# A change to a kernel

A Trainium2 kernel in Tile. Each change is traced through the code before it is run; then its result is given, and at the end why.

## The inputs

The reference program's inputs, by name, type and shape:

~~~text
L0_attn_u: float32 [8, 512, 256]
L0_attn_in_proj_w: float32 [1552, 256]
L0_attn_conv_w: float32 [1024, 1, 4]
L0_attn_conv_b: float32 [1024]
L0_attn_dt_bias: float32 [8]
L0_attn_A_log: float32 [8]
L0_attn_D: float32 [8]
L0_attn_fc_D_w: float32 [8, 512]
L0_attn_norm_w: float32 [512]
L0_attn_out_proj_w: float32 [256, 512]
L0_ffn_Wr: float32 [256, 8]
L0_ffn_br: float32 [8]
L0_ffn_W1: float32 [8, 256, 1024]
L0_ffn_b1: float32 [8, 1024]
L0_ffn_W2: float32 [8, 1024, 256]
L0_ffn_b2: float32 [8, 256]
L1_attn_Wq: float32 [256, 256]
L1_attn_Wk: float32 [256, 256]
L1_attn_Wv: float32 [256, 256]
L1_attn_Wo: float32 [256, 256]
L1_attn_W_down_kv: float32 [256, 64]
L1_attn_W_up_k: float32 [64, 256]
L1_attn_W_up_v: float32 [64, 256]
L1_ffn_router_w: float32 [8, 256]
L1_ffn_router_b: float32 [8]
L1_ffn_experts_inter: float32 [7, 256, 1024]
L1_ffn_experts_out: float32 [7, 1024, 256]
~~~

## The kernel

This version passes the check below. Parts that the changes do not touch are left out, as marked.

~~~python
import itertools
from contextlib import ExitStack
import concourse.bass as bass
import concourse.tile as tile
from concourse import mybir
from concourse._compat import with_exitstack
from concourse.masks import make_identity
FP = mybir.dt.float32
I32 = mybir.dt.int32
AF = mybir.ActivationFunctionType
ALU = mybir.AluOpType
AX = mybir.AxisListType
PSUM = bass.MemoryType.PSUM
DRAM = bass.MemoryType.DRAM
P = 128
B, S, DM = 8, 512, 256
NT = B * S
NTILE = NT // P
TPB = S // P
KC = DM // P
EPS = 1e-5
DI, NH, HD, DS = 512, 8, 64, 128
HP2 = P // 2
HC = DI // P
NXBC = 8
NE, FF = 8, 1024
# ... lines 27 to 33 left out
AH, AD, DL = 16, 16, 64
VW = AH * (AD + 1) + 16
# ... lines 36 to 40 left out
def bc(ap, axis, shape):
    return ap.unsqueeze(axis).to_broadcast(shape)
@with_exitstack
def tile_kernel(ctx: ExitStack, tc: tile.TileContext, t, out: bass.AP):
    nc = tc.nc
    V, A, G, T, Y = nc.vector, nc.scalar, nc.gpsimd, nc.tensor, nc.sync
    const = ctx.enter_context(tc.tile_pool(name="const", bufs=1))
    dram = ctx.enter_context(tc.tile_pool(name="dram", bufs=1, space=DRAM))
    def ctile(name, shape, dtype=FP, pool=None):
        return (pool or const).tile(shape, dtype, name=name, tag=name)
    def load(name, shape, pool=None):
        w = ctile("w_" + name, shape, pool=pool)
        Y.dma_start(out=w, in_=t[name])
# ... lines 54 to 60 left out
        G.affine_select(out=m, in_=ones, pattern=[[step, P]], compare_op=op, fill=0.0, base=0, channel_multiplier=cm)
# ... lines 62 to 67 left out
    G.iota(pidx, pattern=[[0, 1]], base=0, channel_multiplier=1, allow_small_or_imprecise_dtypes=True)
    iota_e = ctile("iota_e", [P, NE])
    G.iota(iota_e, pattern=[[1, NE]], base=-NE, channel_multiplier=0, allow_small_or_imprecise_dtypes=True)
    iota_t = ctile("iota_t", [P, NTILE])
    G.iota(iota_t, pattern=[[P, NTILE]], base=0, channel_multiplier=0, allow_small_or_imprecise_dtypes=True)
    iota_p = ctile("iota_p", [P, P])
    G.iota(iota_p, pattern=[[1, P]], base=0, channel_multiplier=0, allow_small_or_imprecise_dtypes=True)
    nowhere = ctile("nowhere", [P, 1])
    G.iota(nowhere, pattern=[[0, 1]], base=NT + 1, channel_multiplier=1, allow_small_or_imprecise_dtypes=True)
# ... lines 77 to 80 left out
    x1 = dram.tile([NT, DM], FP, name="x1", tag="x1")
    xtd = dram.tile([B, P, KC, S], FP, name="xtd", tag="xtd")
    exd = dram.tile([4, P, P], FP, name="exd", tag="exd")
    EDGE = P // NH
    fdd = dram.tile([B, NH, S], FP, name="fdd", tag="fdd")
    xn1 = dram.tile([NT + P, DM], FP, name="xn1", tag="xn1")
    def rows_of(src, b):
        return src[b * S : (b + 1) * S, :].rearrange("(c p) d -> p c d", p=P)
# ... lines 89 to 96 left out
        for _ in range(3):
# ... lines 98 to 103 left out
        shape = [P, n, NE]
# ... lines 105 to 118 left out
        shape = [P, n, NE]
# ... lines 120 to 128 left out
    def ranks(pool, bank, mask, hold):
        t = mask.shape[1]
        shape = [P, t, NE]
        flat = mask.rearrange("p t e -> p (t e)")
        both = bank("both", [P, 2, t * NE])
        T.matmul(both[:, 0, :], row_lt, flat, start=True, stop=True)
        T.matmul(both[:, 1, :], ones, flat, start=True, stop=True)
        held = hold([P, 2, t * NE])
# ... lines 137 to 166 left out
    def entries(pool, blocks, lo, hi, pair):
# ... lines 168 to 171 left out
        V.tensor_tensor(of, bc(hi, 2, [P, n, blocks]), bc(iota_p[:, :blocks], 1, [P, n, blocks]), ALU.is_equal)
        what = pool.tile([P, n, blocks, 2], FP, name="en_w", tag="en_w", bufs=2)
        V.tensor_tensor(what, bc(of, 3, [P, n, blocks, 2]), bc(pair, 2, [P, n, blocks, 2]), ALU.mult)
        return row_of, what
    def enter(to, entry, first, last):
        row_of, what = entry
        n = row_of.shape[1]
        for i in range(n):
            T.matmul(
                to.rearrange("p b k -> p (b k)"), row_of[:, i, :], what[:, i].rearrange("p b k -> p (b k)"),
                start=(first and i == 0), stop=(last and i == n - 1),
# ... lines 183 to 189 left out
    def project(xT, lat, flat, rows, vd, bank):
# ... lines 191 to 199 left out
        def store(keep):
            while len(ready) > keep:
                to, of = ready.pop(0)
                Y.dma_start(out=to, in_=of)
        for o in range(KC):
# ... lines 205 to 210 left out
            ready.append((rows["q"][o * P : (o + 1) * P, :], fl))
            yield
        for i, r in SIDES:
# ... lines 214 to 219 left out
            ready.append((rows["k"].rearrange("(o p) s -> p o s", p=P)[:, :, i * HS : (i + 1) * HS], fl))
            yield
        for i, r in SIDES:
# ... lines 223 to 230 left out
            ready.append((vd[:, 2 * i : 2 * i + 2], vt0[:, 2 * i : 2 * i + 2]))
            yield
        store(0)
    def with_ones(vt):
        G.memset(vt[:, :, : AH * (AD + 1)].rearrange("p t (h e) -> p t h e", e=AD + 1)[:, :, :, AD:], 1.0)
        G.memset(vt[:, :, AH * (AD + 1) :], 0.0)
# ... lines 237 to 242 stand in the diff
    m2 = l0.enter_context(tc.tile_pool(name="m2", bufs=2, reuse_waits="tile"))
    mp = l0.enter_context(tc.tile_pool(name="mp", bufs=1, space=PSUM, reuse_waits="tile"))
    r0 = ExitStack()
    r0p = r0.enter_context(tc.tile_pool(name="r0", bufs=2, reuse_waits="tile"))
    r0b = r0.enter_context(tc.tile_pool(name="r0b", bufs=1, reuse_waits="tile"))
# ... lines 248 to 254 stand in the diff
            Y.dma_start(
                out=us[-1][:, k * TPB : (k + 1) * TPB, :], in_=rows_of(t["u"], order[2 * len(us) - 2 + k])
            )
    ask()
    w_small = load("w_small", [P, KC, 2 * NH + NE], l0c)
    ask(), ask(), ask()
    dt_bias = load("dt_bias", [P, 2 * NH], l0c)
    a_log = load("a_log", [P, 2 * NH], l0c)
    br = load("br", [P, NE], l0c)
    conv_w = load("conv_w", [P, NXBC, 4], l0c)
    conv_b = load("conv_b", [P, NXBC], l0c)
    d_rep = load("d_rep", [P, HC], l0c)
    d_col = load("d_col", [NH, 1], l0c)
# ... lines 268 to 277 stand in the diff
    for d in range(2):
        for q in range(2):
            r = slice(q * HP2, (q + 1) * HP2)
            G.tensor_copy(TRI[d][r, :], MSK[d][r, r])
    pick = ctile("pick", [P, NH], pool=l0c)
    V.tensor_copy(pick, ident[:, :NH])
    for k in range(1, HC):
        V.tensor_tensor(pick, pick, ident[:, 32 * k : 32 * k + NH], ALU.add)
    D3 = [P, NTILE, 2 * NH]
    f2 = "p t e -> p (t e)"
    dt = l0c.tile(D3, FP, name="dt", tag="dt")
    da = l0c.tile([P, 2, NTILE, NH], FP, name="da", tag="da")
    table0 = l0c.tile([P, NBLK, 2], FP, name="table0", tag="table0")
    number0 = l0c.tile([P, NBLK], I32, name="number0", tag="number0")
    ea = l0c.tile([P, 2 * NH], FP, name="ea", tag="ea")
    w_idx = l0c.tile([P, NBLK], I32, name="w_idx", tag="w_idx")
    dec_tok = l0c.tile([P, 2, NTILE, NH], FP, name="dec_tok", tag="dec_tok")
    mid = l0c.tile([P, NTILE, NH], FP, name="mid", tag="mid")
    dec_all = l0c.tile([P, 2, NTILE, NH], FP, name="dec_all", tag="dec_all")
    def bank(name, shape, tag="gen"):
        return mp.tile(shape, FP, name=name, tag=("e", "s")[tag] if isinstance(tag, int) else tag, bufs=2)
    def row(name):
        return m2.tile([P, S], FP, name=name, tag="row", bufs=8)
    proj = r0b.tile([P, NTILE, 2 * NH + NE], FP, name="proj0", tag="proj0")
    def rows_in():
        G2 = 2 * TPB
        Y.dma_start(out=last_rows_of(xn0), in_=bc(zero, 1, [P, 4, DM // 4]))
        xTs, turned, summed = {}, [], []
        def finish(n):
            for _ in range(n):
                if summed:
                    for b, pp in summed.pop(0):
                        V.tensor_copy(proj[:, b * TPB : (b + 1) * TPB, :], pp)
                if turned:
                    both, halves = turned.pop(0)
# ... lines 313 to 315 left out
                    for b in both:
                        pp = bank("pp", [P, TPB, 2 * NH + NE], 1)
                        for c in range(TPB):
                            for k in range(KC):
                                T.matmul(
                                    pp[:, c, :], xTs[b][:, k, c * P : (c + 1) * P], w_small[:, k, :],
                                    start=(k == 0), stop=(k == KC - 1),
                                )
                        pps.append((b, pp))
                        if b > 1:
                            Y.dma_start(out=xtd[b], in_=xTs[b])
                    summed.append(pps)
        for u, b0 in zip(us, order[::2]):
            both = (b0, b0 + 1)
# ... lines 330 to 369 left out
        A.activation(u, u, AF.Exp, scale=-1.0)
# ... lines 371 to 388 left out
    def route0():
# ... lines 390 to 409 left out
        end = big.tile([P, NE], FP, name="end", tag="end")
# ... lines 411 to 422 left out
        for i in range(0, NTILE + n, n):
            at = slice(i, i + n)
# ... lines 425 to 433 left out
        G.iota(iota_b, pattern=[[1, NBLK]], base=0, channel_multiplier=0, allow_small_or_imprecise_dtypes=True)
# ... lines 435 to 467 left out
        Y.dma_start(out=exd.rearrange("g p l -> p g l"), in_=e8)
# ... lines 469 to 471 left out
    with ExitStack() as es:
        p1, p2, psum = m1, m2, mp
# ... lines 474 to 493 left out
        held = {}
        def blocks():
            nonlocal e2
            r0.close()
            e2 = es.enter_context(tc.tile_pool(name="e2", bufs=2, side="right", reuse_waits="tile"))
# ... lines 499 to 507 left out
            def put(yo, number):
                one = G.indirect_dma_start(
# ... lines 510 to 521 left out
            for j in range(NBLK):
                xdT, (w1, w2) = nxt, (held.pop((name, j)) for name in ("w1", "w2"))
                b12 = w2[:, FC * DM :]
                yo = e2.tile([P, DM], FP, name="yo", tag="yo")
                A.mul(yo, b12[:, FC:], table0[:, j, 1:2])
                hT = [e2.tile([P, FC // 2, P], FP, name="hT", tag="hT", bufs=2) for _ in range(2)]
# ... lines 528 to 551 left out
                yp = bank("y_ps", [P, DM], "e")
                for f in range(FC):
                    T.matmul(
                        yp, hT[f // 4][:, f % 4, :], w2[:, f * DM : (f + 1) * DM], start=(f == 0), stop=(f == FC - 1)
# ... lines 556 to 566 left out
        def late():
            asked, normed = {}, {}
            shape = [P, TPB]
            def ask(b):
                asked[b] = tl.tile([P, TPB, DM], FP, name="xr", tag="xr", bufs=3)
                Y.dma_start(out=asked[b], in_=rows_of(x1, b))
            def add(b):
                G.dma_start(out=asked[b], in_=rows_of(yt0, b), accum_op=ALU.add)
            def norm(b):
                while batch_done <= b:
                    yield
                while b >= 3 and b - 3 not in turned:
                    yield
                if b == B - 1:
                    x = final
                else:
                    if b not in asked:
                        ask(b)
                        yield
                        yield
                        add(b)
                        yield
# ... lines 589 to 595 stand in the diff
                    V.bn_stats(st, x[:, c, :])
                    V.bn_aggr(mv[:, c, :], st)
                if b + 1 < B - 1 and batch_done > b + 1 and (b < 2 or b - 2 in turned):
                    ask(b + 1)
                yield
# ... lines 601 to 610 left out
                for c in range(TPB):
                    A.activation(
                        x[:, c, :], x[:, c, :], AF.Identity, bias=nm[:, c : c + 1], scale=rs[:, c : c + 1]
                    )
                yield
                Y.dma_start(out=rows_of(xn1, b), in_=x)
                yield
                normed[b] = x
            def turn(b):
                while b not in normed:
# ... lines 621 to 629 left out
                turned.add(b)
                pp = late_bank("pp1", [P, TPB, NE])
                for c in range(TPB):
                    for k in range(KC):
                        T.matmul(
# ... lines 635 to 641 stand in the diff
                rows = rows_qk()
                vd = dram.tile([P, TPB, VW], FP, name="vd", tag="vd", bufs=B)
                yield from project(
                    xT, lat, lambda n: tl.tile([P, S], FP, name=n + "c", tag="qkc", bufs=3), rows, vd, late_bank
                )
                kept[b] = (rows, vd)
            known = set()
            def route(lo, hi):
                while hi - 1 not in known:
# ... lines 651 to 654 left out
                with tc.tile_pool(name=f"rt{lo}", bufs=1, side="right", reuse_waits="tile") as pool:
# ... lines 656 to 658 left out
                    m1, oh1 = first_max(pool, pr, "a")
# ... lines 660 to 663 left out
                    m2, oh2 = first_max(pool, mask, "b")
                    yield
                    for k, (m, oh) in enumerate(((m1, oh1), (m2, oh2))):
                        pos = pool.tile([P, n], FP, name="pos", tag="pos")
                        V.tensor_scalar(pos, m, 0.0, None, ALU.is_gt)
                        V.tensor_tensor(oh, oh, bc(pos, 2, shape), ALU.mult)
# ... lines 670 to 677 left out
                    V.tensor_tensor(rank, rank, bc(carry, 1, shape), ALU.add)
                    V.tensor_tensor(carry, carry, count, ALU.add)
                    V.tensor_scalar(mask, rank, float(CAP), None, ALU.is_lt)
                    G.memset(mask[:, :, NE1 : NE1 + 1], 0.0)
                    V.tensor_tensor(rank, rank, bc(base, 1, shape), ALU.add)
                    for k, oh in enumerate((oh1, oh2)):
                        yield
                        V.tensor_tensor(oh, oh, mask, ALU.mult)
                        at = slots_of(pool, oh, rank, "k")
                        V.tensor_scalar(at, at, float(FAR), None, ALU.add)
                        locate(pool, at, place[:, 0, tiles, k], place[:, 1, tiles, k])
                with tc.tile_pool(name=f"en{lo}", bufs=1, side="right", reuse_waits="tile") as pool:
                    ready = []
                    for b in range(lo, hi + 1):
                        yield
                        ahead = []
                        for h in range(2):
                            if b < hi:
                                at = slice(b * TPB + 2 * h, b * TPB + 2 * h + 2)
                                ahead.append(entries(
                                    pool, NSLOT1 // P, place[:, 0, at].rearrange("p t k -> p (t k)"),
                                    place[:, 1, at].rearrange("p t k -> p (t k)"),
                                    pairs[:, at].rearrange("p t k e -> p (t k) e"),
# ... lines 701 to 710 left out
            both = [itertools.chain.from_iterable(norm(b) for b in range(B))]
# ... lines 712 to 718 left out
        def second_weights():
            nonlocal l1c, tl, w_r, rb, w_q, w_uk, w_uv, w_kv, band, slots, place, pairs, carry, base, proj1, noop, vt0
            es.close()
            l1c = ctx.enter_context(tc.tile_pool(name="l1c", bufs=1, side="right", reuse_waits="tile"))
            tl = tls.enter_context(tc.tile_pool(name="tl", bufs=1, side="right", reuse_waits="tile"))
# ... lines 724 to 752 left out
            both = tl.tile([P, 2, KC, DM], FP, name="w_kt", tag="xr", bufs=3)
# ... lines 754 to 766 left out
            for k in range(KC):
                for o in range(KC):
                    T.matmul(
                        wp[:, k, :], both[:, 0, o, k * P : (k + 1) * P], w_dn[:, o, :],
# ... lines 771 to 780 left out
        class Batch:
            def __init__(self, b):
                self.b = b
            def load(self):
                self.xT = p2.tile([P, KC, S], FP, name="xT", tag="xT")
                Y.dma_start(out=self.xT, in_=xtd[self.b])
# ... lines 787 to 793 left out
            def conv(self, q, out_):
                pj = self.project(HC + q)
                cv = row("cv")
                A.activation(cv, pj, AF.Identity, bias=conv_b[:, q : q + 1], scale=conv_w[:, q, 3:4])
                def taps():
# ... lines 799 to 802 left out
                    th = row("th")
# ... lines 804 to 806 left out
            def x_part(self, q):
                if q == 0:
                    self.x = p1.tile([P, HC, S], FP, name="x", tag="x")
                return self.conv(q, self.x[:, q, :])
            def bc_part(self, q):
                if q == 0:
                    self.bc = p2.tile([P, NXBC - HC, S], FP, name="bc", tag="bc")
                return self.conv(HC + q, self.bc[:, q, :])
            def skip(self):
                fp = bank("fp", [P, S])
                for k in range(HC):
                    T.matmul(fp[32 * k : 32 * k + 32, :], fcd[:, k, :], self.x[:, k, :], start=True, stop=True)
                four = row("four")
                A.copy(four, fp)
                def rest():
                    fs = bank("fs", [NH, S])
                    T.matmul(fs, pick, four, start=True, stop=True)
                    fd = row("fd")
                    A.activation(fd[:NH, :], fs, AF.Identity, bias=d_col)
                    Y.dma_start(out=fdd[self.b], in_=fd[:NH, :])
                return rest
            def ask(self, k):
                if k == 0:
                    self.fr = {}
                self.fr[k] = p2.tile([P, S], FP, name="fr", tag="fr")
                for i in range(2):
                    Y.dma_start(
# ... lines 834 to 840 stand in the diff
                    if k + 2 < HC:
                        self.ask(k + 2)
                def second(k):
                    y, x = self.yT[:, k, :], self.x[:, k, :]
                    for to, of in ((slice(1, S), slice(0, S - 1)), (slice(0, S - 1), slice(1, S))):
                        V.scalar_tensor_tensor(y[:, to], x[:, of], d_rep[:, k : k + 1], y[:, to], ALU.mult, ALU.add)
                return chain([(p, k) for k in range(HC) for p in (first, second)])
            def tokens(self, c):
# ... lines 849 to 852 left out
                for k in range(HC):
                    T.transpose(xp[:, k * P : (k + 1) * P], self.x[:, k, cols], ident)
                xt = row("xt")
                A.copy(xt, xp)
                for d in range(2):
                    xdt = self.xdt[c, d] = p2.tile([P, DI], FP, name="xdt", tag="xdt", bufs=8)
                    G.tensor_tensor(heads(xdt), heads(xt), bc(dt[:, i, d * NH : (d + 1) * NH], 2, HP), ALU.mult)
                def b_part():
                    bp = bank("bp", [P, 2, P])
                    need = [d for d in range(2) if c != (TPB - 1, 0)[d]]
                    for d in need:
                        T.transpose(bp[:, d, :], self.bc[:, 2 * d, cols], ident)
                    bt = self.b_tok[c] = p2.tile([P, 2, P], FP, name="b_tok", tag="b_tok", bufs=5)
                    A.copy(bt[:, need[0] : need[-1] + 1, :], bp[:, need[0] : need[-1] + 1, :])
# ... lines 867 to 879 stand in the diff
                        G.dma_start(out=self.u, in_=rows_of(yt0, self.b), accum_op=ALU.add)
                    y = self.yT[:, k, :]
                    V.scalar_tensor_tensor(y, y, 0.5, self.z[:, k, :], ALU.mult, ALU.mult)
                    A.activation(self.z[:, k, :], y, AF.Square)
                return chain([(part, k) for k in range(HC)])
            def squares(self):
                ps = bank("ss", [P, S])
                for k in range(HC):
                    T.matmul(ps[32 * k : 32 * k + 32, :], ones[:, :32], self.z[:, k, :], start=True, stop=True)
                self.ss = row("ssr")
                A.copy(self.ss, ps)
            def scale(self):
                ps = bank("sm", [P, TPB])
                for c in range(TPB):
                    T.matmul(ps[:, c : c + 1], self.ss[:, c * P : (c + 1) * P], share, start=True, stop=True)
                shape = [P, TPB]
                ms = p2.tile(shape, FP, name="ms", tag="ms")
                def mean():
                    V.tensor_scalar(ms, ps, EPS, None, ALU.add)
                    self.rs = rsqrt(p2, ms, shape)
                return mean
            def output(self, c):
                op = bank("op", [P, DM])
                for k in range(HC):
                    T.matmul(
                        op, self.yT[:, k, c * P : (c + 1) * P], w_out[:, k, :], start=(k == 0), stop=(k == HC - 1)
                    )
                def add():
# ... lines 908 to 915 stand in the diff
                self.b, self.step, self.d = n // 8, n % 8 // 2, n % 2
                self.c = TPB - 1 - self.step if self.d else self.step
                self.i = self.b * TPB + self.c
                self.cols = slice(self.c * P, (self.c + 1) * P)
                self.first, self.last = self.step == 0, self.step == TPB - 1
            def prepare(self):
                d = self.d
                self.au = p1.tile(HH, FP, name="au", tag="au")
                G.tensor_tensor(self.au, bc(da[:, d, self.i, :], 2, HH), bc(TRI[d], 1, HH), ALU.mult)
                if not self.first:
                    self.ex = p2.tile([P, HC, P], FP, name="ex", tag="ex", bufs=3)
                    at = self.i % EDGE * NH
                    for i in range(2):
                        Y.dma_start(
                            out=self.ex[HD * i : HD * (i + 1), :, :],
                            in_=bc(exd[2 * d + self.i // EDGE, at + i : at + NH : 2, :], 0, [HD, HC, P]),
                        )
            def segments(self):
                seg = psum.tile([P, 2, NH, HP2], FP, name="seg", tag="seg", bufs=1)
# ... lines 935 to 940 left out
                self.mt = p2.tile(H3, FP, name="mt", tag="mt")
# ... lines 942 to 950 left out
            def pairs(self, batch):
                self.bt = batch
                self.cT = batch.bc[:, 1 + 2 * self.d, self.cols]
                cb = bank("cb", [P, P], "s")
                T.matmul(cb, batch.bc[:, 2 * self.d, self.cols], self.cT, start=True, stop=True)
                self.cbm = p2.tile([P, P], FP, name="cbm", tag="cbm")
                V.tensor_tensor(self.cbm, cb, MSK[self.d], ALU.mult)
                self.xdt = batch.xdt[self.c, self.d]
                if not self.last:
                    self.xdd = p2.tile([P, DI], FP, name="xdd", tag="xdd")
                    G.tensor_tensor(
                        heads(self.xdd), heads(self.xdt), bc(dec_tok[:, self.d, self.i, :], 2, HP), ALU.mult
                    )
            def weigh(self):
                V.tensor_tensor(self.mt, self.mt, bc(self.cbm, 1, H3), ALU.mult)
            def inside(self):
                yd = bank("yd", [P, HC, P], "s")
# ... lines 968 to 977 left out
                self.yv = self.bt.yT[:, :, self.c * P + sh + lo : self.c * P + sh + hi]
# ... lines 979 to 1006 left out
        pending = []
        def slot(work=None):
            new = work() if work else None
            pending[:] = [more for more in [p() for p in pending] if callable(more)]
            if callable(new):
                pending.append(new)
        e2 = None
        with tc.manual_schedule(engines=ENGINES):
            rows, rest, sizes = itertools.chain(route0(), blocks()), late(), step_sizes()
# ... lines 1016 to 1042 left out
            def others(n):
# ... lines 1044 to 1054 left out
                elif j == 2:
                    put(past, "scale"), put(next_, "x_part", 2), put(next_, "x_part", 3)
                elif j == 3:
                    put(past, "output", 0), put(next_, "bc_part", 0), put(past, "output", 1)
                elif j == 4:
                    put(past, "output", 2), put(next_, "skip"), put(past, "output", 3)
# ... lines 1061 to 1064 left out
                else:
                    if b + 2 < B:
# ... lines 1067 to 1069 left out
            def fill(n):
                for _ in range(n):
                    if next(rows, "end") == "end":
                        next(rest, None)
            for n in range(N):
                batch_done = n // 8 - (n % 8 < 5)
# ... lines 1076 to 1081 left out
                def turn():
                    slot(work.pop(0) if work else None)
# ... lines 1084 to 1088 left out
                if n % 8 == 5 and next_:
                    pending.append(beginning)
                fill(1)
# ... lines 1092 to 1097 left out
                fill(1)
# ... lines 1099 to 1101 left out
                fill(1)
# ... lines 1103 to 1106 left out
                fill(1)
                while work:
                    turn()
                if n % 8 < 2 or n >= N - 12:
                    fill(1)
                if n % 8 == 4 and next_:
                    next_.ask(0), next_.ask(1)
                if n == 2:
                    Y.dma_start(out=w_out, in_=t["w_out"])
                if n == 3:
                    for k in range(HC):
# ... lines 1118 to 1149 stand in the diff
            for c in range(2):
                at = e * TPB + half * 2 + c
                G.indirect_dma_start(
                    out=xd[:, c, :], out_offset=None, in_=xn1,
                    in_offset=bass.IndirectOffsetOnAxis(ap=number1[:, at : at + 1], axis=0),
# ... lines 1155 to 1157 left out
        def expert_w1(e):
            w1 = e1.tile([P, KC, FF], FP, name="e_w1", tag="e_w1")
            Y.dma_start(out=w1, in_=t["ei"][e])
            return w1
        def experts():
            nonlocal number1
# ... lines 1164 to 1169 left out
            for e in range(NE1):
                w2 = e1.tile([P, FC, DM], FP, name="e_w2", tag="e_w2")
                Y.dma_start(out=w2, in_=t["eo"][e])
                for half in range(2):
# ... lines 1174 to 1193 left out
                    yo = e2.tile([P, 2, DM], FP, name="e_yo", tag="e_yo")
                    for c in range(2):
                        yp = bank("e_yp", [P, DM])
# ... lines 1197 to 1202 left out
                        at = e * TPB + half * 2 + c
                        A.mul(yo[:, c, :], yp, slots[:, at, 1:2])
                        G.indirect_dma_start(
                            out=x1, out_offset=bass.IndirectOffsetOnAxis(ap=number1[:, at : at + 1], axis=0),
                            in_=yo[:, c, :], in_offset=None, bounds_check=NT - 1, oob_is_err=False,
                            compute_op=ALU.add,
                        )
# ... lines 1210 to 1216 stand in the diff
                    if by:
                        by.dma_start(out=to, in_=of)
                    else:
                        loads.append((to, of))
                got.append(wide)
        loads = []
        def load_some(k):
            for to, of in loads[:k]:
                Y.dma_start(out=to, in_=of)
# ... lines 1226 to 1232 stand in the diff
            return got
        def columns(tq):
            tq = tq.rearrange("p g (i r) -> p (g i) r", r=32)
            sm = p2.tile([P, 8], FP, name="smq", tag="smq")
            V.reciprocal(sm, tq[:, :, AD])
            oq = p2.tile([P, 8, AD], FP, name="oq", tag="oq")
            V.tensor_tensor(oq, tq[:, :, :AD], bc(sm, 2, [P, 8, AD]), ALU.mult)
            return oq.rearrange("p h d -> p (h d)")
        def first_heads(oT, os):
            for c in range(TPB):
                at = slice(c * P, (c + 1) * P)
                tq = bank("tq", [P, 2, P])
                for k in range(2):
                    T.transpose(tq[:, k, :], os[k][:, at], ident)
# ... lines 1247 to 1251 left out
                A.copy(oT[:, 0, at], tp)
                yield
        class Ending:
            def __init__(self, b, c, op, held):
                self.i, self.c, self.op, self.oT, self.os = b * TPB + c, c, op, held[0], held[3]
                self.at = slice(c * P, (c + 1) * P)
            def out(self):
                self.last = p2.tile([P, P], FP, name="osq", tag="osq")
                A.copy(self.last, self.op[:, self.at])
            def divide(self):
                tq = psum.tile([P, 2, P], FP, name="tq", tag="s_ps", bufs=4)
                T.transpose(tq[:, 0, :], self.os[:, self.at], ident)
                T.transpose(tq[:, 1, :], self.last, ident)
                self.oq = columns(tq)
            def back(self):
                tp = psum.tile([P, P], FP, name="tb", tag="s_ps", bufs=4)
                T.transpose(tp, self.oq, ident)
                A.copy(self.oT[:, 1, self.at], tp)
            def project(self):
# ... lines 1271 to 1292 stand in the diff
            while B - 2 not in finished:
# ... lines 1294 to 1300 stand in the diff
                self.q, self.k, self.v = inputs["q"][g], inputs["k"][g], inputs["v"]
            def scores(self):
                cols = slice(self.c * P, (self.c + 1) * P)
                at = S - P - self.c * P
                sp = [psum.tile([P, S], FP, name="s_ps", tag="s_ps", bufs=4) for _ in range(4)]
# ... lines 1306 to 1314 stand in the diff
                    V.tensor_tensor_reduce(
                        out=self.p[i], in0=self.p[i], in1=band[:, at : at + S], scale=1.0,
                        scalar=-3.0e38, op0=ALU.mult, op1=ALU.max, accum_out=mx[:, i : i + 1],
                    )
                V.tensor_scalar(self.ng, mx, -1.0, None, ALU.mult)
            def exps(self, heads):
                for i in heads:
                    A.activation(self.p[i], self.p[i], AF.Exp, bias=self.ng[:, i : i + 1])
# ... lines 1323 to 1329 stand in the diff
            def values(self, pT, op):
                half = self.c // 2
                for k in range(TPB):
                    for i in range(4):
                        h = 4 * self.g + i
                        T.matmul(
                            op[32 * i : 32 * i + 32, half * 2 * P : (half + 1) * 2 * P],
                            self.v[:, k, h * (AD + 1) : h * (AD + 1) + 32], pT[i][:, k, :],
                            start=(k == 0), stop=(k == TPB - 1),
                        )
# ... lines 1340 to 1346 stand in the diff
                    urgent.insert(0, first_heads(held[0], held[1:]))
                return
            os = p1.tile([P, S], FP, name="os", tag="row", bufs=2)
            A.copy(os, op)
            Y.dma_start(out=od[g].rearrange("i r s -> (i r) s"), in_=os)
            yield
            if g % 2 == 0:
# ... lines 1354 to 1360 stand in the diff
                Y.dma_start(out=oT[64 * gg : 64 * gg + 64, j, :], in_=od[2 * j + gg, :, :AD, :])
                Y.dma_start(
                    out=sm[64 * gg : 64 * gg + 64, :],
                    in_=od[2 * j + gg, :, AD, :].rearrange("i (p f) -> i p f", f=32),
# ... lines 1365 to 1367 left out
            Y.dma_start(out=rd[8 * j : 8 * j + 8, :].rearrange("h (p f) -> (h p) f", f=32), in_=sm)
            rb = p1.tile([P, S], FP, name="rb", tag="row", bufs=2)
            Y.dma_start(out=rb, in_=bc(rd[8 * j : 8 * j + 8, :], 1, [8, AD, S]))
            yield
            yield
            V.tensor_tensor(oT[:, j, :], oT[:, j, :], rb, ALU.mult)
            yield
            if g == 3:
# ... lines 1376 to 1384 stand in the diff
            urgent, idle, chains = [], [], []
            WORK = NE1 * 2 * (1 + FC + 2 * FC // 2)
            LAST = 117
            spent = 0
            def due():
                return WORK * (n - ready - 2) / (LAST - ready - 2)
            rows, work, ready, e1, number1 = combine(), None, None, None, None
            half_done = []
            late_left = True
# ... lines 1394 to 1401 stand in the diff
                    try:
                        spent += queue[0] is work
                        if next(queue[0]):
                            half_done[:] = queue[:1]
                        else:
                            half_done.clear()
                        return True
                    except StopIteration:
                        queue.pop(0)
                if late_left:
                    last_rows(1)
                return late_left
            def more():
                if spent == WORK:
                    next(rows, None)
            def follow():
                nonlocal work, ready, e1, e2
                if late_left:
                    pass
                elif ready is None:
                    ready = n
                    tls.close()
                    e1 = es.enter_context(tc.tile_pool(name="f1", bufs=1, side="right", reuse_waits="tile"))
                    e2 = es.enter_context(tc.tile_pool(name="f2", bufs=2, side="right", reuse_waits="tile"))
                    work = experts()
                    next(work)
# ... lines 1428 to 1434 stand in the diff
            done = []
            tails = []
            for n in range(N + 3):
                if n < N:
                    b, g, c = steps[n]
                    if (g, c) == (2, 0) and b + 1 < B:
                        got = inputs_of(b + 1)
                    if (g, c) == (1, 0) and b < B - 1:
                        own_rows(b)
# ... lines 1444 to 1450 stand in the diff
                        od = dram.tile([4, 4, 32, S], FP, name="od", tag="od", bufs=2)
                        rd = dram.tile([AH, S], FP, name="rd", tag="rd", bufs=2)
                        scratch = (od, rd, [])
                    now = Step(b, g, c, now_in)
                    now.scratch = scratch
                    done.append(now)
                    now.scores()
                load_some(6)
                if n == N + 1:
                    for one in tails:
                        one.back()
                for chain in list(chains):
                    if next(chain, "end") == "end":
# ... lines 1464 to 1476 stand in the diff
                    elif s.c == TPB - 1:
                        chains.append(divide(s.b, s.g, s_op, *s.scratch))
                        next(chains[-1], None)
                if begun and (pair or m < 2 or n < N // 2):
# ... lines 1481 to 1487 stand in the diff
                if 0 <= m < N:
                    done[m].transpose(s_pT, (2, 3))
                if begun:
                    fill()
                if 1 <= n <= N:
                    done[n - 1].exps((0, 1))
                if begun:
                    fill() or more()
# ... lines 1496 to 1498 left out
                if n == N:
                    for one in tails:
                        one.out()
                    for one in tails:
                        one.divide()
            for _ in rows:
                pass
            for one in tails[2:]:
                one.out()
            for one in tails[:2]:
                one.project()
            for part in ("divide", "back", "project"):
                for one in tails[2:]:
                    getattr(one, part)()
            while fill() or chains:
                for chain in list(chains):
                    if next(chain, "end") == "end":
                        chains.remove(chain)
            for _ in rows:
                pass
def layout(i):
    import numpy as np
    def rows(w):
# ... lines 1522 to 1528 left out
    a = {
        "u": i["L0_attn_u"].reshape(NT, DM),
        "w_in": rows(w_in[:, :n_in]),
        "w_small": rows(np.concatenate([w_in[:, n_in:], i["L0_ffn_Wr"]], axis=1)),
        "w_out": rows(i["L0_attn_out_proj_w"].T),
        "norm_w": cols(i["L0_attn_norm_w"]),
        "conv_w": rows(i["L0_attn_conv_w"].reshape(-1, 4)),
# ... lines 1536 to 1538 left out
        "fcd": rows(np.pad(i["L0_attn_fc_D_w"].T, ((0, 0), (0, 32 - NH)))),
# ... lines 1540 to 1543 left out
        "w2": np.concatenate([
            i["L0_ffn_W2"].reshape(NE, FC, P, DM).transpose(0, 2, 1, 3).reshape(NE * P, FC * DM),
            i["L0_ffn_b1"].reshape(NE, FC, P).transpose(0, 2, 1).reshape(NE * P, FC), np.repeat(i["L0_ffn_b2"], P, 0),
        ], axis=1),
        "w_r": rows(i["L1_ffn_router_w"].T),
        "rb": every(i["L1_ffn_router_b"]),
        "w_q": rows(i["L1_attn_Wq"]),
        "w_kt": rows(i["L1_attn_Wk"].T),
# ... lines 1552 to 1578 left out
~~~

## The check

Each version is built for the chip and then run in the instruction-level simulator with its race detector on. The run must end, and the outputs must be finite and agree with the reference within bounds. A version can fail by a data race, a semaphore race, a deadlock, NaN or inf, wrong values, a read of memory that it has not written, or a refusal by the build. The simulator fills memory that was never written with NaN and refuses most reads of bytes that still belong to an earlier tile. Tile gives a tile its slot at its first write; tiles of one tag take their slots in the order in which the code first writes them, while other ready work may be reordered; a deadlock over slots is found when the kernel is built.

## Change 1, to the kernel above

~~~diff
--- before.py
+++ after.py
@@ -237,6 +237,7 @@
         return vt
     def rows_qk():
         return {n: dram.tile([DM, S], FP, name=n + "d", tag=n + "d", bufs=B) for n in ("q", "k")}
+    mz = ctx.enter_context(tc.tile_pool(name="mz", bufs=1, reuse_waits="tile"))
     l0 = ctx.enter_context(ExitStack())
     l0c = l0.enter_context(tc.tile_pool(name="l0c", bufs=1, reuse_waits="tile"))
     m1 = l0.enter_context(tc.tile_pool(name="m1", bufs=1, reuse_waits="tile"))
@@ -248,7 +249,7 @@
     us = []
     order = [*range(2, B), 0, 1]
     def ask():
-        pool, tag, bufs = ((m1, "z", 1), (m2, "yT", 2), (m2, "yT", 2), (m2, "bc", 2))[len(us)]
+        pool, tag, bufs = ((mz, "z", 1), (m2, "yT", 1), (mz, "yTz", 1), (m2, "bc", 2))[len(us)]
         both = pool.tile([P, HC, S], FP, name=tag, tag=tag, bufs=bufs).rearrange("p k s -> p (k s)")
         us.append(both.rearrange("p (t d) -> p t d", d=DM))
         for k in range(2):
@@ -268,10 +269,10 @@
     fcd = load("fcd", [P, HC, 32], l0c)
     norm_w = load("norm_w", [P, HC], l0c)
     w_in = load("w_in", [P, KC, 2 * P * HC + NXBC * P - DI], l0c)
-    w_out = ctile("w_out", [P, HC, DM], pool=l0c)
+    w_out = ctile("w_out", [P, HC, DM], pool=mz)
     V.tensor_scalar(conv_w, conv_w, 0.5, None, ALU.mult)
     V.tensor_scalar(conv_b, conv_b, 0.5, None, ALU.mult)
-    share = ctile("share", [P, 1], pool=l0c)
+    share = ctile("share", [P, 1], pool=mz)
     G.memset(share, 1.0 / (32 * DI))
     LOW, MSK = (row_gt, row_lt), (row_le, row_ge)
     TRI = [l0c.tile([P, HP2], FP, name=f"half{d}", tag=f"half{d}") for d in range(2)]
@@ -589,7 +590,7 @@
                         yield
                         yield
                     x = asked.pop(b)
-                    Y.dma_start(out=rows_of(x1, b), in_=x)
+                Y.dma_start(out=rows_of(x1, b), in_=x)
                 mv = tl.tile([P, TPB, 2], FP, name="mv1", tag="mv1", bufs=2)
                 for c in range(TPB):
                     st = tl.tile([P, 6], FP, name="st1", tag="st1", bufs=4)
@@ -635,7 +636,8 @@
                             pp[:, c, :], xT[:, k, c * P : (c + 1) * P], w_r[:, k, :],
                             start=(k == 0), stop=(k == KC - 1),
                         )
-                yield
+                if b < B - 2:
+                    yield
                 V.tensor_copy(proj1[:, b * TPB : (b + 1) * TPB, :], pp)
                 known.add(b)
                 lat = tl.tile([P, HS], FP, name="lat", tag="lat")
@@ -834,7 +836,8 @@
                         out=self.fr[k][HD * i : HD * (i + 1), :], in_=bc(fdd[self.b, 2 * k + i, :], 0, [HD, S])
                     )
             def start(self):
-                self.yT = p2.tile([P, HC, S], FP, name="yT", tag="yT")
+                pool, tag = (mz, "yTz") if self.b % 2 else (p2, "yT")
+                self.yT = pool.tile([P, HC, S], FP, name="yT", tag=tag, bufs=1)
                 def first(k):
                     by = V if self.b else G
                     by.tensor_tensor(self.yT[:, k, :], self.x[:, k, :], self.fr[k], ALU.mult)
@@ -867,13 +870,14 @@
                 return b_part
             def z_part(self, o):
                 if o == 0:
-                    self.z = p1.tile([P, HC, S], FP, name="z", tag="z")
+                    self.z = mz.tile([P, HC, S], FP, name="z", tag="z")
                 pj = self.project(o)
                 th = row("tz")
                 A.activation(th, pj, AF.Tanh, scale=0.5)
                 return lambda: V.scalar_tensor_tensor(self.z[:, o, :], th, 1.0, pj, ALU.add, ALU.mult)
             def gate(self):
-                self.u = p1.tile([P, TPB, DM], FP, name="u", tag="u", bufs=2)
+                pool, tag = (mz, "uz") if self.b % 2 else (p1, "u")
+                self.u = pool.tile([P, TPB, DM], FP, name="u", tag=tag)
                 Y.dma_start(out=self.u, in_=rows_of(t["u"], self.b))
                 def part(k):
                     if k == 2 and self.b == B - 1:
@@ -908,8 +912,8 @@
                     x = self.u[:, c, :]
                     to = final[:, c, :] if self.b == B - 1 else x
                     V.scalar_tensor_tensor(to, op, self.rs[:, c : c + 1], x, ALU.mult, ALU.add)
-                    if c == TPB - 1:
-                        Y.dma_start(out=rows_of(x1, self.b), in_=final if self.b == B - 1 else self.u)
+                    if c == TPB - 1 and self.b < B - 1:
+                        Y.dma_start(out=rows_of(x1, self.b), in_=self.u)
                 return add
         class Chunk:
             def __init__(self, n):
@@ -1118,32 +1122,47 @@
                         V.tensor_scalar(w_out[:, k, :], w_out[:, k, :], norm_w[:, k : k + 1], None, ALU.mult)
                     A.dma_start(out=last_rows_of(xn1), in_=bc(zero, 1, [P, 4, DM // 4]))
             last = batch[B - 1]
-            pending.append(last.gate())
             while pending:
                 slot()
-                fill(1)
+            gated = last.gate()
+        def ending():
+            nonlocal gated, final, batch_done
+            while callable(gated):
+                gated = gated()
+                yield
+            yield
             last.squares()
-            fill(3)
-            slot(last.scale)
-            fill(3)
-            slot()
+            yield
+            last.scale()()
+            yield
             while B - 4 not in turned:
-                fill(1)
+                yield
             final = tl.tile([P, TPB, DM], FP, name="xr", tag="xr", bufs=3)
             for c in range(TPB):
-                slot(lambda: last.output(c))
-                fill(2)
-            slot()
+                last.output(c)()
+                yield
             batch_done = B
+        end_chain = ending()
     l0.close()
     l1 = ctx.enter_context(ExitStack())
     res = l1.enter_context(tc.tile_pool(name="res", bufs=1, reuse_waits="tile"))
-    x_sb = res.tile([P, NTILE, DM], FP, name="x_sb", tag="x_sb")
-    with tc.tile_pool(name="a1", bufs=1, reuse_waits="tile") as p1, tc.tile_pool(name="a2", bufs=2, reuse_waits="tile") as p2, tc.tile_pool(
-        name="ap", bufs=1, space=PSUM
-    , reuse_waits="tile") as psum, ExitStack() as es:
+    sums = {}
+    def x_of(b):
+        two = b // 2
+        if two not in sums:
+            pool, tag = (res, "x0") if two == 0 else (res, "x1") if two == 1 else (mz, "yTz") if two == 2 else (mz, "z")
+            both = pool.tile([P, HC, S], FP, name="x_sb", tag=tag, bufs=1).rearrange("p k s -> p (k s)")
+            sums[two] = both.rearrange("p (t d) -> p t d", d=DM)
+        return sums[two][:, b % 2 * TPB : (b % 2 + 1) * TPB, :]
+    with ExitStack() as es:
+        def pool(name, bufs=1, **kw):
+            return es.enter_context(tc.tile_pool(name=name, bufs=bufs, reuse_waits="tile", **kw))
+        p1, pk, p2, pq = pool("a1"), pool("ak"), pool("a2", 2), pool("aq")
+        few, turns, psum = pool("ab", space=PSUM), pool("at", space=PSUM), pool("ap", space=PSUM)
         def bank(name, shape):
-            return psum.tile(shape, FP, name=name, tag="bank", bufs=1)
+            return few.tile(shape, FP, name=name, tag="bank", bufs=1)
+        def row(name):
+            return p1.tile([P, S], FP, name=name, tag="row", bufs=2)
         late_bank = bank
         def expert_rows(e, half):
             xd = e2.tile([P, 2, DM], FP, name="e_xd", tag="e_rows")
@@ -1210,7 +1229,7 @@
                         yield
         def spread(rows, got, n, by=None):
             for g in range(4):
-                wide = p2.tile([P, S], FP, name=n + "T", tag=n + "T", bufs=6)
+                wide = (pk if n == "k" else pq).tile([P, S], FP, name=n + "T", tag=n + "T", bufs=6)
                 for i in range(4):
                     h = 4 * g + i
                     to, of = wide[32 * i : 32 * i + AD, :], rows[h * AD : (h + 1) * AD, :]
@@ -1226,7 +1245,7 @@
             del loads[:k]
         def inputs_of(b):
             rows, vd = kept.pop(b)
-            got = {"q": [], "k": [], "v": p2.tile([P, TPB, VW], FP, name="vt", tag="vt")}
+            got = {"q": [], "k": [], "v": pk.tile([P, TPB, VW], FP, name="vt", tag="vt", bufs=2)}
             Y.dma_start(out=got["v"], in_=vd)
             for n in ("q", "k"):
                 spread(rows[n], got[n], n)
@@ -1271,22 +1290,23 @@
                 fp = psum.tile([P, DM], FP, name="finq", tag="s_ps", bufs=4)
                 for j in range(KC):
                     T.matmul(fp, self.oT[:, j, self.at], w_o[:, j, :], start=(j == 0), stop=(j == KC - 1))
-                V.tensor_tensor(x_sb[:, self.i, :], x_sb[:, self.i, :], fp, ALU.add)
-                Y.dma_start(out=out[self.i * P : (self.i + 1) * P, :], in_=x_sb[:, self.i, :])
+                x = x_of(self.i // TPB)[:, self.c, :]
+                V.tensor_tensor(x, x, fp, ALU.add)
+                Y.dma_start(out=out[self.i * P : (self.i + 1) * P, :], in_=x)
         def finish(b, oT):
             for c in range(TPB):
                 fp = bank("fin", [P, DM])
                 for j in range(KC):
                     T.matmul(fp, oT[:, j, c * P : (c + 1) * P], w_o[:, j, :], start=(j == 0), stop=(j == KC - 1))
-                fo = p2.tile([P, DM], FP, name="fo", tag="fo")
+                fo = p2.tile([P, DM], FP, name="fo", tag="fo", bufs=6)
                 A.copy(fo, fp)
-                xi = x_sb[:, b * TPB + c, :]
+                xi = x_of(b)[:, c, :]
                 V.scalar_tensor_tensor(xi, xi, noop[:, b * TPB + c : b * TPB + c + 1], fo, ALU.mult, ALU.add)
                 yield
             finished.add(b)
         def combine():
             def add(b):
-                G.dma_start(out=x_sb[:, b * TPB : (b + 1) * TPB, :], in_=rows_of(x1, b), accum_op=ALU.add)
+                G.dma_start(out=x_of(b), in_=rows_of(x1, b), accum_op=ALU.add)
             for b in (B - 1, *range(B - 2)):
                 add(b)
             yield
@@ -1294,7 +1314,7 @@
                 yield
             add(B - 2)
             for b in range(B - 1):
-                G.dma_start(out=rows_of(out, b), in_=x_sb[:, b * TPB : (b + 1) * TPB, :])
+                G.dma_start(out=rows_of(out, b), in_=x_of(b))
         class Step:
             def __init__(self, b, g, c, inputs):
                 self.b, self.g, self.c = b, g, c
@@ -1306,9 +1326,9 @@
                 for i in range(4):
                     r = slice(32 * i, 32 * i + AD)
                     T.matmul(sp[i], self.q[r, cols], self.k[r, :], start=True, stop=True)
-                self.p = [p2.tile([P, S], FP, name="s1", tag="s1", bufs=12) for _ in range(4)]
-                mx = p2.tile([P, 4], FP, name="mx", tag="mx", bufs=4)
-                self.ng = p2.tile([P, 4], FP, name="ng", tag="ng", bufs=4)
+                self.p = [pq.tile([P, S], FP, name="s1", tag="s1", bufs=12) for _ in range(4)]
+                mx = pq.tile([P, 4], FP, name="mx", tag="mx", bufs=4)
+                self.ng = pq.tile([P, 4], FP, name="ng", tag="ng", bufs=4)
                 for i in range(4):
                     V.tensor_scalar(self.p[i], sp[i], -CLAMP, CLAMP, ALU.max, ALU.min)
                 for i in range(4):
@@ -1323,7 +1343,7 @@
             def transpose(self, pT, heads):
                 cc = self.c % 2
                 for i in heads:
-                    pp = psum.tile([P, TPB, P], FP, name="p_ps", tag="p_ps", bufs=2)
+                    pp = turns.tile([P, TPB, P], FP, name="p_ps", tag="p_ps", bufs=2)
                     for k in range(TPB):
                         T.transpose(pp[:, k, :], self.p[i][:, k * P : (k + 1) * P], ident)
                     A.copy(pT[i][:, :, cc * P : (cc + 1) * P], pp)
@@ -1340,7 +1360,7 @@
         def divide(b, g, op, od, rd, held):
             if b == B - 1:
                 if g == 0:
-                    held.append(p1.tile([P, KC, S], FP, name="oT", tag="oT"))
+                    held.append(mz.tile([P, KC, S], FP, name="oT", tag="uz"))
                 held.append(p1.tile([P, S], FP, name="ol", tag="ol", bufs=3))
                 A.copy(held[-1], op)
                 if g == 1:
@@ -1354,7 +1374,7 @@
                 return
             j = g // 2
             if j == 0:
-                held.append(p1.tile([P, KC, S], FP, name="oT", tag="oT"))
+                held.append(mz.tile([P, KC, S], FP, name="oT", tag="uz"))
             oT = held[0]
             sm = p2.tile([P, 32], FP, name="sm", tag="sm")
             for gg in range(2):
@@ -1376,9 +1396,9 @@
                 urgent.insert(0, finish(b, oT))
         with tc.manual_schedule(engines=ENGINES):
             rows, vd = kept.pop(0)
-            got = {"q": [], "k": [], "v": p2.tile([P, TPB, VW], FP, name="vt", tag="vt")}
+            got = {"q": [], "k": [], "v": pk.tile([P, TPB, VW], FP, name="vt", tag="vt", bufs=2)}
+            spread(rows["k"], got["k"], "k", A)
             spread(rows["q"], got["q"], "q", Y)
-            spread(rows["k"], got["k"], "k", A)
             Y.dma_start(out=got["v"], in_=vd)
             w_o = load("w_o", [P, KC, DM], p1)
             finished = set()
@@ -1394,8 +1414,7 @@
             def last_rows(k):
                 nonlocal late_left
                 for _ in range(k):
-                    if next(rest, "end") == "end":
-                        late_left = False
+                    late_left = [next(one, "end") for one in (end_chain, rest)] != ["end", "end"]
             def fill():
                 nonlocal spent
                 while queue := half_done or urgent or (idle if idle and spent < due() else []):
@@ -1428,7 +1447,7 @@
                 elif n == ready + 1:
                     next(work)
             def own_rows(b):
-                Y.dma_start(out=x_sb[:, b * TPB : (b + 1) * TPB, :], in_=rows_of(xn1, b))
+                Y.dma_start(out=x_of(b), in_=rows_of(xn1, b))
             steps = [(b, g, c) for b in range(B) for g in range(4) for c in range(TPB)]
             N = len(steps)
             last_rows(1)
@@ -1444,7 +1463,7 @@
                         if b == B - 2:
                             own_rows(B - 1)
                     if b == B - 1 and g == 0:
-                        xi = x_sb[:, b * TPB + c, :]
+                        xi = x_of(b)[:, c, :]
                         V.tensor_scalar(xi, xi, noop[:, b * TPB + c : b * TPB + c + 1], None, ALU.mult)
                     if (g, c) == (0, 0):
                         now_in = got
@@ -1464,13 +1483,13 @@
                         chains.remove(chain)
                 if ready is not None and n == ready + 3:
                     idle.append(work)
-                begun = n >= 1
+                begun = True
                 m = n - 2
                 pair = m >= 2 and m % 2 == 0
                 if pair:
                     s = done[m - 1]
                     if s.c == 1:
-                        s_op = psum.tile([P, S], FP, name="o_ps", tag="o_ps", bufs=1)
+                        s_op = few.tile([P, S], FP, name="o_ps", tag="o_ps", bufs=1)
                     s.values(s_pT, s_op)
                     if m > N - TPB:
                         tails += [Ending(s.b, c, s_op, s.scratch[2]) for c in (s.c - 1, s.c)]
@@ -1481,7 +1500,7 @@
                     fill()
                 if 0 <= m < N:
                     if m % 2 == 0:
-                        s_pT = [p2.tile([P, TPB, 2 * P], FP, name="pT", tag="pT", bufs=5) for _ in range(4)]
+                        s_pT = [pq.tile([P, TPB, 2 * P], FP, name="pT", tag="pT", bufs=5) for _ in range(4)]
                     done[m].transpose(s_pT, (0, 1))
                 if begun:
                     fill() or more()
~~~

### Trace

1. The diff, hunk by hunk.
 - A left pool `mz` opens before `l0`. The tags `z`, `yTz` and `uz`, together with `w_out` and `share`, live there.
 - `ask()` moves `us[0]` to `mz`/`z` and `us[2]` to `mz`/`yTz`. `m2`/`yT` drops to one slot.
 - `norm` writes `x1` for every batch, and `add` stops writing it for `b == 7`.
 - `turn` skips one `yield` for `b` of 6 and 7.
 - `start`, `z_part` and `gate` choose pools by the parity of the batch.
 - The end of batch 7 becomes the generator `ending()`, and the old `fill` calls go.
 - `x_sb` becomes `x_of(b)`: tags `x0` and `x1` in `res`, then `yTz` and `z` in `mz`.
 - Layer 1's pools split into `a1`, `ak`, `a2`, `aq` and PSUM `ab`, `at`, `ap`. `row` is redefined, `fo` gets six buffers, and `oT` takes tag `uz`.
 - `k` is spread before `q`. `last_rows` drives two generators, and `begun` is always true.

2. Pool order and lifetime. `mz` opens on `ctx` before `l0`, so `l0.close()` leaves it live. After that close, `ending` uses `last.z` (`mz`/`z`), `last.yT` (batch 7 is odd, so `mz`/`yTz`), `last.u` (`mz`/`uz`), `w_out`, `share` and the constant `ones`. `norm_w` was already multiplied into `w_out` at `n == 3`. No printed operand of `ending` comes from a closed pool.

3. Rebound names. `squares` calls `row("ssr")` and `bank("ss", [P, S])`. Both are closure names, so after `l0` they reach `p1`/`row` (two slots) and `few`/`bank` (one slot). `scale` calls `bank("sm", ...)` and `rsqrt(p2, ...)` with the new `p2`. Two arguments fit the new signature of `bank`. `for chain in list(chains)` rebinds `chain` only once `chains` is non-empty, which needs step `c == 3` of `g == 0`. The gate parts come in the first ticks, before that.

4. Tag sizes. `z` and `yTz` are 4*512*4 = 8192 bytes per partition. `x_of` regroups 2048 elements as 8 x 256, and its halves are `[0:4]` and `[4:8]`. `uz` is 4*256*4 = 4096 bytes, and `oT` is 2*512*4 = 4096. The shapes agree.

5. Layer 0 slots. Before, `yT` had two slots in `m2`; now there is one in `m2` and one in `mz`. `us[1]` precedes even batches, and `us[2]` odd ones. Alternating batches over two single slots is the same rotation as before. `u` likewise goes from two slots to one plus one. This closes.

6. PSUM banks. `few` holds `bank` and `o_ps` (2), `turns` holds `p_ps` (2), and `psum` holds `s_ps` (4). That makes 8, the count the Trainium skill's PSUM page gives. `ss` is [128, 512] fp32, one bank. `squares` writes four column groups of 32 partitions, and its copy follows them.

7. Does `x1` lose a write or a read? For `b < 7`, `add()` writes `u`, `ask` reads it, `accum_op` adds `yt0`, and `norm` writes back. For `b == 7`, `x = final`, and the dedented `Y.dma_start(out=rows_of(x1, b), in_=x)` writes it before the in-place `A.activation`. The `yt0` part entered `u` at `k == 2`. `while batch_done <= b` holds `norm(7)` until `ending` sets `batch_done = B`. The experts start only after `late_left` is false, so their scatter-adds follow.

8. Slots handed from layer 0 to layer 1. `x_of(4)` writes `yTz` at `(b, g, c) == (4, 1, 0)`, n = 68. `x_of(6)` writes `z` at n = 100. `oT` writes `uz` after `g == 1` of batch 0, at about n = 10. If `output(3)` came later in the code than that `oT`, `oT` would wait for a reader behind it. `ending` needs about four gate ticks, a few for `squares` and `scale`, then four outputs, roughly a dozen. Each `n` gives several `fill()` calls from n = 0, and the queues ahead of `last_rows` are empty then. It ends in the first few steps unless `while B - 4 not in turned` holds it.

9. Can the single `bank` slot close a cycle? `turn(b)` does `turned.add(b)`, matmuls into `pp = late_bank(...)`, then for `b < 6` yields before `V.tensor_copy(proj1..., pp)`. `last_rows` steps `end_chain` first. If `turn(4)` paused there in layer 1, the next tick would write `op` in the same slot. V would then hold `add` of `op` ahead of the copy of `pp`, which is a cycle. The same applies to `turn(5)` against the bank users of `ending` that V reads, `scale` and `output`.

10. Which turns fall in layer 1? `batch_done = n // 8 - (n % 8 < 5)` reaches 5 at n = 45, 6 at n = 53 and 7 at n = 61. So `norm(4)` may begin 19 trips before the end, with at least four fills a trip and five in the last twelve, about 88. `norm(5)` has about 55. `norm(6)` has about 15, and `norm(7)` starts only after `ending`. If `rest` keeps pace, turns 0 to 5 end before layer 1 and exactly 6 and 7 remain, the two for which the yield is removed. The pace depends on when `rows` runs out, since `fill` steps `rest` only after that, and on lines 390 to 567 and 712 to 718, which are left out. The cycle of step 9 stays possible, not shown.

11. The removed fills also fed `kept.pop(0)`. Batch 0 may be normalised from n = 13, so it would be projected by n = 63 on the same pace. The old tail's roughly 19 fills are not needed for it under step 10.

12. `project` after `turn`, in the same bank. `ready.append(...)` and then `yield` take an SBUF tile, `fl` or `vt0`, so the bank seems read before each yield; lines 191 to 230 are partly left out. Each `ending` tick writes and reads its bank within the tick: `squares` copies to `ss`, `scale()()` runs `mean`, and `output(c)()` runs `add`.

13. `final` takes tag `xr` with three slots, after batch 4 is turned. The live ones are then at most batches 5 and 6, so a slot exists. `late_left` stays true until both generators return "end", and `tls.close()` waits for it, so `final` outlives its readers.

14. Space in layer 1. `res` falls by 16 KiB and `p1` loses `oT` (4 KiB). `mz` adds 24 KiB plus `share`, and `fo` adds 4 KiB. The growth is about 8 KiB a partition. The total cannot be formed, because `tl`, `l1c`, `rt` and `en` are partly left out.

15. `begun = True` lets n = 0 call `fill()`; `n`, `queue` lists and `rest` exist by then. `k` before `q` changes only the DMA order, as each tag keeps its own slots. The reads of `x_of` in `combine` follow `own_rows` for all eight batches.

16. Weighing. No printed line fails for certain. The riskiest new access is `bank("op")` beside a paused `pp`. It is closed for batches 6 and 7 by `if b < B - 2:`, and for 4 and 5 step 10 does not show it closed. Next is the 8 KiB of growth. The forecast is a pass, with a slot deadlock as the likeliest failure.

Verdict before the run: it passes the check (chance of passing: 64 in 100).

### Result

The version passed the check. It also gave the right result on a Trainium2 chip.

## Why change 1 passed

A near version read memory that it had not written, or went out of bounds:

~~~text
RuntimeError: Attempt to read data for sbuf tensor z_8483 (id: 1229) accessed memory that's potentially conflicting with
  - z_7490 (line 873, id: 1086)
~~~

From that version to this one:

~~~diff
--- before.py
+++ after.py
@@ -1123,4 +1123,6 @@
                     A.dma_start(out=last_rows_of(xn1), in_=bc(zero, 1, [P, 4, DM // 4]))
             last = batch[B - 1]
+            while pending:
+                slot()
             gated = last.gate()
         def ending():
~~~

The drain before the gate could most easily have broken. `z_part` defers its only write of `self.z[:, o, :]` to a returned lambda, and only `slot` calls what stands in `pending`. `gate` then reads `self.z[:, k, :]`. The old tail put the gate behind the older entries with `pending.append(last.gate())` and drained them together. Now `gated` runs from `ending()`, outside `pending`, so `while pending: slot()` must empty the list first.

The near version lacks just those two lines. No printed call of `slot` follows there, so lambdas still pending would never be issued. Its read of `z_8483` met bytes still counted as `z_7490`'s, created by `self.z = mz.tile(...)`. `mz` has one slot for `z`. Likely these are the `z` tiles of batches 7 and 6, and the reader is the first gate part whose slice was unwritten; the message names neither batch nor reading instruction.

The deciding rule comes from the code and the message: a deferred write must be issued before its reader. Tile orders the instructions it is given and cannot add one never issued. Which entries remain in `pending` depends partly on left-out lines. The near version on a chip: not run.

The trace in hindsight. The forecast was right, but no step examined the drain: step 1 lists `ending()` and the lost `fill` calls, and step 2 names `last.z` without asking who issues its writes. Step 10's "about 88" undercounts: the printed fills for n = 45 to 63 are 19*4 + 12 + 2 = 90, the 2 from `n % 8 < 2` at 48 and 49. Step 1 is false where it says that `z_part` chooses its pool by the parity of the batch: it always takes `mz`/`z`. Step 10 calls lines 390 to 567 left out, though some of them are printed. Steps 10 and 11 rested on left-out pacing and step 12 partly on lines 191 to 230. The run shows no deadlock from step 9's cycle and that step 14's growth fits. The access that step 16 calls riskiest, `op` beside a paused `pp`, did not block this version.

To carry over. When a reader moves out of a list of deferred callables into its own generator, check that the list is fully run before it starts, since unissued writes leave the tile's bytes to an earlier one.
